# A change to a kernel

A Trainium2 kernel in raw Bass for eight cores. Each change is traced through the code before it is run; then its result is given, and at the end why.

## The inputs

From the reference program:

~~~python
kernel_name = 'mk_seq_postln_d1_jaxref_1024_f1c22a'
~~~

The reference program's inputs, by name, type and shape, before any split over the cores:

~~~text
L0_attn_src: float32 [2, 8192, 1024]
L0_attn_ln1_g: float32 [1024]
L0_attn_ln1_b: float32 [1024]
L0_attn_ln2_g: float32 [1024]
L0_attn_ln2_b: float32 [1024]
L0_attn_W1: float32 [1024, 4096]
L0_attn_b1: float32 [4096]
L0_attn_W2: float32 [4096, 1024]
L0_attn_b2: float32 [1024]
L0_ffn_Wg: float32 [8, 1024]
L0_ffn_bg: float32 [8]
L0_ffn_w1: float32 [8, 2048, 1024]
L0_ffn_w2: float32 [8, 1024, 1024]
~~~

## The kernel

This version passes the check below. Parts that the changes do not touch are left out, as marked.

~~~python
import numpy as np
import ml_dtypes
import concourse.bass as bass
import concourse.mybir as mybir
from concourse.bass_utils import run_bass_kernel_spmd
F32 = mybir.dt.float32
BF16 = mybir.dt.bfloat16
I32 = mybir.dt.int32
U32 = mybir.dt.uint32
AF = mybir.ActivationFunctionType
ALU = mybir.AluOpType
AX = mybir.AxisListType
NCORES = 8
T = 2048
HALO = 256
TH = T + 2 * HALO
D = 1024
DC = 8
H = 16
S = 8192
DFF = 4096
NHC = DFF // 128
NT = T // 128
NKT = TH // 128
# ... lines 25 to 27 left out
LN_EPS = 1e-5
# ... lines 29 to 41 left out
SBUF_END = 229376 - 64
class Ctr:
    def __init__(self, nc, name):
        self.h = nc.alloc_semaphore(name)
        self.n = 0
    def inc(self, instr, k=1):
        instr.then_inc(self.h, k)
        self.n += k
        return (self.h, self.n)
    def now(self):
        return (self.h, self.n)
class Bump:
    def __init__(self, lo, hi):
        self.at, self.hi = lo, hi
    def take(self, nbytes):
        o = (self.at + 31) // 32 * 32
        self.at = o + nbytes
        assert self.at <= self.hi, (self.at, self.hi)
        return o
class Builder:
# ... lines 62 to 64 left out
        self.te, self.ve, self.se, self.sy, self.ge = nc.tensor, nc.vector, nc.scalar, nc.sync, nc.gpsimd
# ... lines 66 to 75 left out
    def wait(self, eng, *toks):
        for tok in toks:
            if tok is None:
                continue
            h, n = tok
            key = (eng.engine, id(h))
            if self.seen.get(key, 0) >= n:
                continue
            self.seen[key] = n
            eng.wait_ge(h, n)
    def dram(self):
        nc = self.nc
        def ext(name, shape, dt=F32):
            return nc.dram_tensor(name, shape, dt, kind="ExternalInput").ap()
        self.d_srcP = ext("srcP", [TH, D])
# ... lines 91 to 104 left out
        self.d_y = nc.dram_tensor("y_d", [T, D], F32, kind="Internal").ap()
        self.d_acc = nc.dram_tensor("acc_d", [T, D], F32, kind="Internal").ap()
        self.d_pw1 = nc.dram_tensor("pw1_d", [len(PRE), 128, DC, MDFF], BF16, kind="Internal").ap()
        self.d_pw2 = nc.dram_tensor("pw2_d", [len(PRE), 128, DC, D], BF16, kind="Internal").ap()
        self.d_xg = nc.dram_tensor("xg_d", [NSLOT, ROW // 2], I32, kind="Internal").ap()
    def sbuf(self):
        nc = self.nc
        def at(name, shape, dt, off):
            return nc.alloc_sbuf_tensor_at(name, shape, dt, offset=off).ap()
# ... lines 114 to 117 left out
        self.IDENT = con("ident_s", [128, 128], BF16)
# ... lines 119 to 126 left out
        self.VONES = con("vones_s", [128, NKT], BF16)
        self.CTALL = con("ctall_s", [128, NT, E], F32)
        self.NEGM = con("negm_s", [128, 1], F32)
        self.MROW = con("mrow_s", [128, 1], F32)
# ... lines 131 to 137 left out
        self.ST = [con(f"st{k}_s", [128, 12], F32) for k in range(4)]
        self.MV = [con(f"mv{k}_s", [128, 2], F32) for k in range(4)]
        self.VE = [con(f"vee{k}_s", [128, 1], F32) for k in range(4)]
        self.RS = [con(f"rs{k}_s", [128, 1], F32) for k in range(4)]
# ... lines 142 to 156 left out
        g["sl"] = con("g_sl", [128, E], F32)
        g["so"] = con("g_so", [128, 2, E], F32)
        g["sf"] = con("g_sf", [128, 2], F32)
# ... lines 160 to 162 left out
        RO = W2O + 65536
        self.W1 = at("w1_s", [128, DC, DFF], BF16, W1O)
        self.W2 = at("w2_s", [128, NHC, D], BF16, W2O)
        nb = Bump(RO, SBUF_END)
        u01 = nb.take(2 * 4096)
        g1o = nb.take(4096)
        b1o = nb.take(4096)
        self.G1 = at("g1_s", [128, D], F32, g1o)
        self.B1 = at("b1_s", [128, D], F32, b1o)
        self.UBF = at("ubf", [128, D], BF16, nb.take(2048))
        RA = nb.at
# ... lines 174 to 203 stand in the diff
        self.XT = [at(f"xt{k}", [128, DC, CAP], BF16, w.take(DC * CAP * 2)) for k in range(2)]
        self.AB = at("ab", [128, DC, CAP], BF16, w.take(DC * CAP * 2))
        c = Bump(RO, SBUF_END)
        self.XGI = [at(f"xgs{k}", [128, CT, ROW // 2], I32, c.take(CT * ROW * 2)) for k in range(2)]
        self.GA = [at(f"ga{k}", [128, D], F32, c.take(4096)) for k in range(8)]
        self.OS = [at(f"os{k}", [128, D], F32, c.take(4096)) for k in range(NOS)]
        self.SG = [at(f"sg{k}", [128, CAP], BF16, x.take(CAP * 2)) for k, x in enumerate((w, c))]
# ... lines 211 to 213 left out
        self.FX = at("fx", [128, 4, D], BF16, f.take(8192))
        self.FY = at("fy", [128, 4, D], F32, f.take(16384))
        self.FXT = at("fxt", [128, DC, 512], BF16, f.take(8192))
        self.FA = at("fa", [128, DC, 512], BF16, f.take(8192))
        self.FSG = at("fsg", [128, 512], BF16, f.take(1024))
        self.FO = at("fo", [128, D], F32, f.take(4096))
        self.PS = nc.alloc_psum_tensor("ps", [128, 8, 512], F32).ap()
        self.PSB = self.PS.bitcast(BF16)
    def sems(self):
        nc = self.nc
# ... lines 224 to 236 stand in the diff
        self.cAC = [Ctr(nc, f"c_ac{k}") for k in range(4)]
        self.cSB = [Ctr(nc, f"c_sb{k}") for k in range(2)]
        self.cXI = Ctr(nc, "c_xi")
        self.cSC = [Ctr(nc, f"c_sc{k}") for k in range(2)]
        self.cE1 = [Ctr(nc, f"c_e1{k}") for k in range(2)]
        self.cE2 = [Ctr(nc, f"c_e2{k}") for k in range(2)]
        self.cD1 = [Ctr(nc, f"c_d1{k}") for k in range(2)]
        self.cD2 = [Ctr(nc, f"c_d2{k}") for k in range(2)]
        self.cXG = [Ctr(nc, f"c_xg{k}") for k in range(2)]
        self.cGA = [Ctr(nc, f"c_ga{k}") for k in range(8)]
        self.cGS = [Ctr(nc, f"c_gs{k}") for k in range(8)]
        self.cOS = [Ctr(nc, f"c_os{k}") for k in range(NOS)]
# ... lines 249 to 254 left out
    def stats(self, k, src):
        ve, sV = self.ve, self.sV
        ve.bn_stats(self.ST[k][:, 0:6], src[:, 0:512])
        self.wait(ve, sV.inc(ve.bn_stats(self.ST[k][:, 6:12], src[:, 512:1024])))
        self.wait(ve, sV.inc(ve.bn_aggr(self.MV[k], self.ST[k])))
        return sV.inc(ve.tensor_scalar_add(self.VE[k], self.MV[k][:, 1:2], LN_EPS))
# ... lines 261 to 290 stand in the diff
            self.w1_tok = self.cW1.inc(self.ge.dma_start(out=self.W1[:, i, :], in_=r[:, i, :]), 16)
# ... lines 292 to 373 stand in the diff
                if (j, hf) == (0, 1):
                    self.wait(te, t_e4)
                mm = te.matmul(PS[:, b0 + col // 512, col % 512:col % 512 + 128],
                               self.SRCB[64 * hf:64 * hf + 64, (i + j) % 7, hp, :],
                               self.SRCB[64 * hf:64 * hf + 64, (i + 2) % 7, hp, :],
                               start=True, stop=True)
                if t_e4 is None:
                    t_e4 = sT.inc(mm)
            t_qk[n] = sT.inc(mm)
        def ex(n):
            b0 = 3 * (n % 2)
            self.wait(se, t_qk[n])
            if n >= 4:
                self.wait(se, t_pv[n - 4])
# ... lines 388 to 410 stand in the diff
            v_mk[n] = sV.inc(ve.tensor_mul(e, e, tri))
        def group(n):
            i, hp = divmod(n, 8)
            return 3 * i + hp // 3
        def pv(n):
            i, hp = divmod(n, 8)
# ... lines 417 to 429 stand in the diff
                c0 = 130 * (hp % 3) + 65 * hf
                for j in range(5):
                    mm = te.matmul(PS[:, bank, c0:c0 + 65],
                                   ES[:, n % 4, 640 * hf + 128 * j:640 * hf + 128 * j + 128],
                                   self.VTOK[:, (i + j) % 7, hp, 65 * hf:65 * hf + 65],
                                   start=(j == 0), stop=(j == 4))
            t_pv[n] = sT.inc(mm)
        def load_consts():
            for out, in_ in ((self.SUT, self.d_sut), (self.B1T, self.d_b1T), (self.MISC, self.d_misc),
                             (self.WG, self.d_wgT.rearrange("(c p) e -> p c e", p=128)),
                             (self.BG, self.d_bg.broadcast_to([128, E]))):
                self.c2_tok = self.cG1.inc(sy.dma_start(out=out, in_=in_), 16)
            self.cG1.inc(sy.dma_start(out=self.G1, in_=self.d_rows[0:1, :].broadcast_to([128, D])), 16)
            self.g1_tok = self.cG1.inc(sy.dma_start(out=self.B1, in_=self.d_rows[1:2, :].broadcast_to([128, D])), 16)
        def evict(n):
            i, hp = divmod(n, 8)
            if hp not in (2, 5, 7):
                return
            g = group(n)
            bank, k = 6 + g % 2, g % 2
            h0 = 6 * (hp // 3)
            nh = 6 if hp != 7 else 4
            base, pairs = PS.offset + 512 * bank, nh // 2
            sums = bass.AP(PS.tensor, base, [[4096, 128], [130, pairs], [129, 2]])
            vals = bass.AP(PS.tensor, base + 1, [[4096, 128], [130, pairs], [64, 2], [1, 64]])
            rd = self.RD[k][:, 0:nh].rearrange("p (c h) -> p c h", h=2)
            self.wait(ve, t_pv[n])
            self.wait(ve, sV.inc(ve.reciprocal(rd, sums)))
# ... lines 458 to 510 stand in the diff
                    self.prep_ut(t, self.vt_tok[NKT - 1], bank=2 - t)
        self.t_attn = t_pv[NU - 1]
        self.s_attn = s_ex[NU - 1]
        self.v_attn = sV.now()
    def load_u(self, t, *free):
        sy = self.sy
        self.wait(sy, self.ys_tok[t], *free)
        self.u_tok[t] = self.cU[t % 4].inc(sy.dma_start(out=self.U[t % 4], in_=self.d_y[128 * t:128 * t + 128, :]), 16)
    def load_sb(self, t, *free):
        sy = self.sy
        self.wait(sy, *free)
        self.sbl_tok[t] = self.cSB[t % 2].inc(
            sy.dma_start(out=self.SB[t % 2], in_=self.d_srcP[HALO + 128 * t:HALO + 128 * t + 128, :]), 16)
    def add_sb(self, t):
# ... lines 525 to 545 stand in the diff
        if bank == 3:
            self.wait(te, self.x_bank3)
        mm = None
        for dc in range(DC):
            mm = te.matmul(self.PSB[:, bank, 128 * dc:128 * dc + 128], src[:, 128 * dc:128 * dc + 128], self.IDENT,
                           is_transpose=True, start=True, stop=True)
        return self.sT.inc(mm)
    def prep_ut(self, t, *free, bank=3):
        se = self.se
        self.t_ut[t] = self.transpose8(self.UBF1 if t == 1 else self.UBF, self.s_ub[t], bank=bank)
        self.wait(se, self.t_ut[t], *free)
        c = 128 * (t % 2)
        self.s_ut[t] = self.sS.inc(
            se.copy(self.UT[:, :, c:c + 128], self.PSB[:, bank, :].rearrange("p (c n) -> p c n", c=DC)))
        if bank == 3:
            self.x_bank3 = self.s_ut[t]
    def post(self, t):
        ve, se, sy, sV = self.ve, self.se, self.sy, self.sV
        k, u = 2 + t % 2, self.U[t % 4]
        b = 4 + 2 * (t % 2)
        self.wait(ve, self.t_f2[t], self.s_ub[t])
        self.v_f2[t] = sV.inc(ve.tensor_add(u, u, self.PS[:, b:b + 2, :].rearrange("p b n -> p (b n)")))
        self.wait(ve, self.v_f2[t])
        p = self.rstd(k, self.stats(k, u))
        self.wait(ve, sV.inc(ve.scalar_tensor_tensor(u, u, self.MV[k][:, 0:1], self.G2, ALU.subtract, ALU.mult)))
        self.wait(ve, p, self.v_sba[t])
        self.v_sb[t] = sV.inc(ve.scalar_tensor_tensor(u, u, self.RS[k], self.SB[t % 2], ALU.mult, ALU.add))
        self.wait(ve, self.v_sb[t])
        p = self.rstd(k, self.stats(k, u))
        self.wait(ve, p)
        self.v_x1[t] = sV.inc(ve.tensor_scalar(u, u, self.MV[k][:, 0:1], self.RS[k], ALU.subtract, ALU.mult))
        self.wait(sy, self.v_x1[t])
        self.ac_tok[t] = self.cAC[t % 4].inc(sy.dma_start(out=self.d_acc[128 * t:128 * t + 128, :], in_=u), 16)
        if t + 2 < NT:
            self.load_sb(t + 2, self.v_sb[t])
    def hi_cast(self, t):
        se = self.se
        self.wait(se, self.v_x1[t], self.sc_tok.get(t - 2), self.xi_tok if t % 2 else None)
        self.s_hi[t] = self.sS.inc(se.copy(self.HI[t % 2][:, 0:D], self.U[t % 4]))
    def low(self, t):
        ve = self.ve
        self.wait(ve, self.s_hi[t], self.t_lo.get(t - 1))
        self.v_lo[t] = self.sV.inc(ve.tensor_sub(self.LO, self.U[t % 4], self.HI[t % 2][:, 0:D]))
    def gate_hi(self, t):
        se = self.se
        tok = self.transpose8(self.HI[t % 2], self.s_hi[t])
        self.wait(se, tok, self.t_glo.get(t - 1))
        self.x_bank3 = self.s_ht[t] = self.sS.inc(
            se.copy(self.HT, self.PSB[:, 3, :].rearrange("p (c n) -> p c n", c=DC)))
    def gate_lo(self, t):
        te, se = self.te, self.se
        self.wait(te, self.s_ht[t], self.v_cum.get(t - 1))
        mm = None
# ... lines 599 to 602 left out
        self.wait(se, tok, t_h)
        self.x_bank3 = self.s_lt[t] = self.sS.inc(
            se.copy(self.HT, self.PSB[:, 3, :].rearrange("p (c n) -> p c n", c=DC)))
    def gate_mm(self, t):
        te, ve, se, sV = self.te, self.ve, self.se, self.sV
        g, PS = self.G, self.PS
        self.wait(te, self.s_lt[t])
        mm = None
# ... lines 611 to 622 left out
        s_ex = self.sS.inc(se.activation(g["ex"], g["df"], AF.Exp))
# ... lines 624 to 627 left out
        sV.inc(ve.tensor_tensor(g["mm"][:, 0:1], g["ixf"][:, 0:1], g["ixf"][:, 1:2], ALU.min))
        w(ve.tensor_tensor(g["mm"][:, 1:2], g["ixf"][:, 0:1], g["ixf"][:, 1:2], ALU.max))
# ... lines 630 to 632 left out
        self.wait(ve, self.sc_tok.get(t - 2), self.xi_tok if t % 2 else self.v_hi0)
        sV.inc(ve.tensor_scalar(hii[:, W_F:W_F + 16].rearrange("p (a e) -> p a e", a=2), g["ohm"],
                                self.MISC[:, 32 + t:33 + t], BIG, ALU.mult, ALU.add))
        sV.inc(ve.tensor_scalar(hii[:, W_T:W_T + 1], self.MISC[:, 32 + t:33 + t], BIG, None, ALU.add))
        self.wait(ve, s_ex)
# ... lines 638 to 640 left out
        w(ve.tensor_mul(g["ow"], g["oh"], g["w"].unsqueeze(2).broadcast_to([128, 2, E])))
# ... lines 642 to 644 left out
    def gate_cnt(self, t):
        te, ve, ge, sV = self.te, self.ve, self.ge, self.sV
        g, PS = self.G, self.PS
# ... lines 648 to 651 left out
        t_c = self.sT.inc(te.matmul(PS[:, 2, 24:32], self.ONESB, g["ind"], start=False, stop=True,
                                    skip_group_check=True))
        self.wait(ve, t_c)
        w(ve.tensor_add(g["sl"], PS[:, 2, 16:24], self.BASEC))
        self.v_cum[t] = sV.inc(ve.tensor_add(self.BASEC, PS[:, 2, 24:32], self.BASEC))
        w(ve.tensor_mul(g["so"], g["oh"], g["sl"].unsqueeze(1).broadcast_to([128, 2, E])))
        w(ve.tensor_reduce(g["sf"], g["so"], AX.X, ALU.add))
        v_si = sV.inc(ve.tensor_copy(self.SI[t % 2], g["sf"]))
# ... lines 660 to 664 left out
    def ffn(self):
        te, ve, se, sy, ge = self.te, self.ve, self.se, self.sy, self.ge
        sT, sV, sS = self.sT, self.sV, self.sS
        self.sbl_tok, self.v_sba, self.t_f2 = {}, {}, {}
        self.v_f2, self.v_sb, self.v_x1, self.ac_tok, self.s_hi, self.v_lo = {}, {}, {}, {}, {}, {}
        self.t_lo, self.s_ht, self.s_lt, self.t_glo, self.v_ind, self.v_cum, self.sc_tok = {}, {}, {}, {}, {}, {}, {}
        self.x_bank3 = self.s_attn
        after_a = (self.t_attn, self.s_attn, self.v_attn)
        last_ys = tuple(self.ys_tok[i] for i in range(NT - 3, NT))
# ... lines 674 to 687 stand in the diff
        sV.inc(ve.memset(self.HII[1][:, 0:W_F], 0))
        v_in = sV.inc(ve.memset(self.HII[1][:, W_F:ROW // 2], int(BIG)))
        self.wait(ve, self.c2_tok)
        ve.tensor_copy(self.BASEC, self.MISC[:, 24:32])
        self.wait(ve, sV.inc(ve.tensor_copy(self.WGC[:, :, 0:E], self.WG)))
        sV.inc(ve.scalar_tensor_tensor(self.WGC[:, :, E:2 * E], self.WGC[:, :, 0:E], -1.0, self.WG,
                                       ALU.mult, ALU.add))
        lo = self.LO[0:3, :]
        self.wait(ve, self.cB2.now())
        for k in range(3):
            self.wait(ve, sV.inc(ve.tensor_copy(lo, self.B2F)))
            m = self.MISC[0:3, 16 + k:17 + k]
            if k == 0:
                sV.inc(ve.tensor_scalar(self.B2R, lo, m, None, ALU.mult))
            else:
                sV.inc(ve.scalar_tensor_tensor(self.B2R, lo, m, self.B2R, ALU.mult, ALU.add))
            self.wait(ve, sV.inc(ve.tensor_sub(self.B2F, self.B2F, lo)))
        v_b2 = sV.now()
        self.load_u(3, v_b2)
        def clear_lists():
            self.wait(se, v_in)
# ... lines 709 to 716 stand in the diff
        for b in range(NB):
            ta, tb = 2 * b, 2 * b + 1
            pa, pb = ta - 2, tb - 2
            na, nb = ta + 2, tb + 2
            more = b + 1 < NB
            self.wait(te, self.s_ut[ta], self.s_ut[tb])
            for hc in range(NHC):
                n = b * NHC + hc
                bank = n % 2
                if n >= 2:
                    self.wait(te, s_h[n - 2])
                mm = None
                for dc in range(DC):
                    mm = te.matmul(self.PS[:, bank, 0:256], self.W1[:, dc, 128 * hc:128 * hc + 128], self.UT[:, dc, :],
                                   start=(dc == 0), stop=(dc == DC - 1))
                t1 = sT.inc(mm)
                self.wait(se, t1)
# ... lines 734 to 740 stand in the diff
                        self.post(pb)
                    if hc == 1:
                        self.gate_hi(pa)
                    if hc == 4:
                        self.gate_lo(pa)
                    if hc == 10:
                        self.gate_mm(pa)
                    if hc == 12:
                        self.hi_cast(pb)
                    if hc == 14:
                        self.gate_cnt(pa)
                        self.low(pb)
                    if hc == 15:
                        self.gate_hi(pb)
                    if hc == 18:
                        self.gate_lo(pb)
                    if hc == 21:
                        self.gate_mm(pb)
                    if hc == 25:
                        self.gate_cnt(pb)
                    if hc == 28:
                        self.add_sb(ta)
                        self.add_sb(tb)
                    if hc == 26:
                        for go in precast[2 * b - 2:2 * b]:
                            go()
                    if more and hc == 2:
                        self.load_u(na, self.ac_tok[pa], self.s_hi[pa], self.v_lo[pa])
# ... lines 769 to 790 stand in the diff
                    if more and k == 0:
                        if hc == 2:
# ... lines 793 to 800 stand in the diff
                            self.prep_ut(nb)
                    if k == 1:
                        if hc == 22:
                            self.hi_cast(ta)
                            self.low(ta)
                        if not more and hc == 25:
                            self.gate_hi(ta)
                        if not more and hc == 28:
                            self.gate_lo(ta)
                self.t_f2[t] = sT.inc(mm)
# ... lines 811 to 821 left out
    def early_expert_loads(self):
        self.e1_tok, self.e2_tok = {}, {}
        for go in self.load_w1e(0, self.t_f1end):
            go()
    def precast_list(self):
        ge = self.ge
        def part(x, w, lo, hi):
            def go():
                src, dst = ((self.d_mw1, self.d_pw1), (self.d_mw2, self.d_pw2))[w]
                self.pw_tok[x] = self.cPW[x].inc(ge.dma_start(
                    out=dst[x][:, lo:hi, :],
                    in_=src[PRE[x]].rearrange("(c p) n -> p c n", p=128)[:, lo:hi, :]), 16)
            return go
# ... lines 835 to 839 left out
    def moe_entry(self):
        nc = self.nc
        te, ve, se, sy, ge = self.te, self.ve, self.se, self.sy, self.ge
        sV = self.sV
        g = self.G
        self.preload_set("silu_and_others")
        self.wait(ve, sV.now())
        self.wait(ve, sV.inc(ve.tensor_sub(g["sl"], self.BASEC, self.MISC[:, 24:32])))
        self.wait(ve, sV.inc(ve.tensor_reduce(g["df"], g["sl"], AX.X, ALU.max)))
        v_fl = sV.inc(ve.tensor_scalar(self.FLAG, g["df"], float(CAP), None, ALU.is_gt))
        for eng in (te, ve, se, sy, ge):
            self.wait(eng, v_fl)
# ... lines 852 to 858 left out
    def load_w1e(self, e, *free):
        if e in PRE:
            self.wait(self.sy, self.pw_tok[PRE.index(e)], *free)
# ... lines 862 to 864 left out
        def part(c):
            def go():
                self.wait(self.ge, *free)
                self.e1_tok[e] = self.cD1[e % 2].inc(self.ge.dma_start(
                    out=self.W1E[e % 2][:, c:c + 2, :],
                    in_=self.d_mw1[e].rearrange("(c p) n -> p c n", p=128)[:, c:c + 2, :]), 16)
            return go
        return [part(c) for c in (0, 2, 4, 6)]
    def load_w2e(self, e, *free):
        if e in PRE:
            self.wait(self.sy, self.pw_tok[PRE.index(e)], *free)
# ... lines 876 to 878 left out
        self.wait(self.ge, *free)
        self.e2_tok[e] = self.cD2[e % 2].inc(self.ge.dma_start(
            out=self.W2E[e % 2], in_=self.d_mw2[e].rearrange("(c p) n -> p c n", p=128)), 16)
    def sparse(self):
        te, ve, se, sy, ge = self.te, self.ve, self.se, self.sy, self.ge
        sT, sV, sS, sP = self.sT, self.sV, self.sS, self.sP
        PS, PSB = self.PS, self.PSB
# ... lines 886 to 889 left out
        def load_xg(e, *free):
            self.wait(sy, *free)
# ... lines 892 to 906 left out
        na = nb = 0
        def transposes(e, t):
# ... lines 909 to 911 left out
            bank = 4 + 2 * r
# ... lines 913 to 922 left out
            xt, src = self.XT[e % 2][:, :, 128 * t:128 * t + 128], PSB[:, bank, :].rearrange("p (c n) -> p c n", c=DC)
# ... lines 924 to 933 left out
        s_sg, v_a = {}, {}
        pend = []
        for e in range(E):
            k = e % 2
            for t in range(CT):
                gi = CT * e + t
                sl = gi % 8
# ... lines 941 to 943 left out
                if gi >= 8:
                    self.wait(ge, gs_tok[gi - 8], v_o.get(gi - 8))
# ... lines 946 to 952 left out
            for j in range(DC):
# ... lines 954 to 972 left out
                if n >= 2:
                    self.wait(se, v_a[n - 2])
# ... lines 975 to 987 left out
            for t in range(CT):
                gi = CT * e + t
                sl = gi % 8
# ... lines 991 to 995 left out
                for f in range(DC):
                    self.wait(te, v_a[DC * e + f])
# ... lines 998 to 1015 left out
                if e > 0:
                    q = gi % 4
                    p_r = self.rstd(q, self.stats(q, ga))
                    def finish(gi=gi, sl=sl, q=q, p_r=p_r, k=k, t=t, e=e):
                        o = gi % NOS
                        self.wait(ve, p_r, os_tok.get(gi - NOS))
# ... lines 1022 to 1039 left out
        for c in self.cOS:
            self.wait(ge, c.now())
        for c in self.cGS:
            self.wait(ge, c.now())
    def dense(self):
        nc = self.nc
        te, ve, se, sy, ge = self.te, self.ve, self.se, self.sy, self.ge
        fT, fV, fS, fP = (Ctr(nc, "f_" + x) for x in "tvsp")
        fD, fO = Ctr(nc, "f_d"), Ctr(nc, "f_o")
        PS, PSB = self.PS, self.PSB
# ... lines 1050 to 1052 left out
        for eng in (te, ve, se, sy, ge):
            self.wait(eng, *end_b)
# ... lines 1055 to 1057 left out
        for c in range(4):
            rows = self.d_acc[512 * c:512 * c + 512, :].rearrange("(t p) n -> p t n", p=128)
            self.wait(ge, t_end, v_end, o_tok)
            fD.inc(ge.dma_start(out=self.FX, in_=rows), 16)
            self.wait(ge, fD.now())
            d_x = fD.inc(ge.dma_start(out=self.FY, in_=rows), 16)
            self.wait(te, d_x)
            for t in range(4):
                if t:
                    self.wait(te, fS.now())
# ... lines 1068 to 1074 left out
            self.wait(te, fS.now())
            for e in range(E):
                self.wait(ge, t_end, v_end, d_x)
                fD.inc(ge.dma_start(out=W1E, in_=self.d_mw1[e].rearrange("(c p) n -> p c n", p=128)), 16)
                self.wait(ge, fD.now())
                d_w = fD.inc(ge.dma_start(out=W2E, in_=self.d_mw2[e].rearrange("(c p) n -> p c n", p=128)), 16)
                self.wait(te, d_w, v_end)
                for j in range(DC):
                    if j:
                        self.wait(te, fV.now())
# ... lines 1085 to 1091 left out
                    if j:
                        self.wait(se, fV.now())
# ... lines 1094 to 1096 left out
                self.wait(te, fV.now())
                for t in range(4):
                    if t:
                        self.wait(te, fV.now())
# ... lines 1101 to 1112 left out
            for t in range(4):
                y = self.FY[:, t, :]
                fV.inc(ve.bn_stats(self.ST[0][:, 0:6], y[:, 0:512]))
                self.wait(ve, fV.inc(ve.bn_stats(self.ST[0][:, 6:12], y[:, 512:1024])))
                self.wait(ve, fV.inc(ve.bn_aggr(self.MV[0], self.ST[0])))
                self.wait(ge, fV.inc(ve.tensor_scalar_add(self.VE[0], self.MV[0][:, 1:2], LN_EPS)))
# ... lines 1119 to 1129 left out
def make_inputs(core, X):
    bf = ml_dtypes.bfloat16
    b, t0 = core // 4, 2048 * (core % 4)
    src = np.asarray(X["L0_attn_src"][b], np.float32)
    pad = np.zeros((TH, D), np.float32)
    lo, hi = max(0, t0 - HALO), min(S, t0 + T + HALO)
# ... lines 1136 to 1164 left out
def kernel(**inputs):
# ... lines 1166 to 1169 left out
    for c in range(NCORES):
        b, t0 = c // 4, 2048 * (c % 4)
        out[b, t0:t0 + T] = np.asarray(res.results[c]["out"])
    return out
~~~

## The check

Each version is built for the chip and then run in the instruction-level simulator with its race detector on. The run must end, and the outputs must be finite and agree with the reference within bounds. A version can fail by a data race, a semaphore race, a deadlock, NaN or inf, wrong values, a read of memory that it has not written, or a refusal by the build. The simulator fills memory that was never written with NaN and refuses most reads of bytes that still belong to an earlier tile. The race detector takes semaphore waits and drains, with what follows from them, as order. Queue order serves between TensorE's matmuls and transposes, except in the row-tile case below; on another engine it does not order a compute instruction's write after an earlier compute instruction's read, whatever the distance. It also counts as data races, when nothing orders them, two engines on one PSUM bank and 32-partition quadrant, reads included; two matmuls from different row tiles of one tiling mode into one bank and quadrant; and two Pool instructions in which different Q7 cores both read or both write the same 16 partitions, the cores being counted from each operand's start partition. A wait on an engine's compute instruction covers its earlier compute instructions. Most reads of SBUF or PSUM bytes last written under another tensor's name are refused, padding included.

## Change 1, to the kernel above

~~~diff
--- before.py
+++ after.py
@@ -174,30 +174,34 @@
         a = Bump(RA, SBUF_END)
         self.SRCB = at("srcb", [128, 7, DC, 128], BF16, a.take(7 * 2048))
         self.VTOK = at("vtok", [128, 7, 8, 130], BF16, a.take(7 * 2080))
-        self.SF = at("sf", [128, 6, D], F32, a.take(6 * 4096))
+        sfo = a.take(7 * 4096)
+        self.SF = at("sf", [128, 7, D], F32, sfo)
         x = Bump(W2O + 49152, W2O + 65536)
         self.ES = at("es", [128, 4, 1280], BF16, x.take(4 * 2560))
         self.TMP = at("tmpa", [128, 2, 384], F32, x.take(2 * 1536))
         self.ONESF = at("onesf_s", [1, 128], F32, x.take(512))
         self.IDENTF = at("identf_s", [128, 128], F32, x.take(512))
         b = Bump(RA, SBUF_END)
-        u23 = b.take(2 * 4096)
-        self.U = [at("u0", [128, D], F32, u01), at("u1", [128, D], F32, u01 + 4096),
-                  at("u2", [128, D], F32, u23), at("u3", [128, D], F32, u23 + 4096)]
         self.HQ = at("hq", [128, NHC, 256], BF16, b.take(16384))
-        self.G2 = at("g2_s", [128, D], F32, b.take(4096))
-        self.B2F = at("b2f_s", [3, D], F32, u23 + 4096)
-        self.B2L = at("b2l_s", [128, D], F32, b.take(4096))
-        self.SB = [at(f"sb{k}", [128, D], F32, b.take(4096)) for k in range(2)]
+        u3 = b.take(4096)
+        self.B2F = at("b2f_s", [3, D], F32, u3)
         self.HII = [at(f"hi{k}", [128, ROW // 2], I32, b.take(ROW * 2)) for k in range(2)]
         self.HI = [x.bitcast(BF16) for x in self.HII]
         self.LO = at("lo", [128, D], BF16, b.take(2048))
-        assert b.at >= RA + 7 * 2048 + 7 * 2080 + 4 * 4096
+        self.G2 = at("g2_s", [128, D], F32, b.take(4096))
+        self.B2L = at("b2l_s", [128, D], F32, b.take(4096))
+        self.SB = [at(f"sb{k}", [128, D], F32, b.take(4096)) for k in range(2)]
+        assert u3 + 4096 + 2 * 2176 + 2048 <= sfo and b.at <= sfo + 4 * 4096
+        b.at = sfo + 4 * 4096
         self.UT = at("ut", [128, DC, 256], BF16, b.take(4096))
+        u2 = b.take(4096)
+        self.U = [at("u0", [128, D], F32, u01), at("u1", [128, D], F32, u01 + 4096),
+                  at("u2", [128, D], F32, u2), at("u3", [128, D], F32, u3)]
         hto = b.take(2048)
         self.HT = at("ht", [128, DC, 128], BF16, hto)
         self.UBF1 = at("ubf1", [128, D], BF16, hto)
         self.B2R = at("b2r_s", [3, D], BF16, b.take(2048))
+        assert b.at == sfo + 7 * 4096
         self.W1E = [at(f"w1e{k}", [128, DC, MDFF], BF16, W1O + 32768 * k) for k in range(2)]
         self.W2E = [at(f"w2e{k}", [128, DC, D], BF16, W2O + 16384 * k) for k in range(2)]
         w = Bump(W2O + 32768, W2O + 65536)
@@ -224,13 +228,13 @@
         self.sT, self.sV, self.sS, self.sP = (Ctr(nc, "s_" + x) for x in "tvsp")
         self.cC = Ctr(nc, "c_const")
         self.cI = Ctr(nc, "c_ident")
-        self.cFa, self.cFb = Ctr(nc, "c_fa"), Ctr(nc, "c_fb")
+        self.cF = [Ctr(nc, f"c_f{k}") for k in range(3)]
         self.cB2 = Ctr(nc, "c_b2")
         self.cPW = [Ctr(nc, f"c_pw{k}") for k in range(len(PRE))]
-        self.cSF = [Ctr(nc, f"c_sf{k}") for k in range(6)]
+        self.cSF = [Ctr(nc, f"c_sf{k}") for k in range(7)]
         self.cYS = [Ctr(nc, f"c_ys{k}") for k in range(3)]
         self.cW1 = Ctr(nc, "c_w1")
-        self.cW2 = Ctr(nc, "c_w2")
+        self.cW2 = [Ctr(nc, f"c_w2{k}") for k in range(3)]
         self.cG1 = Ctr(nc, "c_g1")
         self.cG2 = Ctr(nc, "c_g2")
         self.cU = [Ctr(nc, f"c_u{k}") for k in range(4)]
@@ -261,30 +265,32 @@
     def rstd(self, k, v_ve):
         self.wait(self.ge, v_ve)
         return self.sP.inc(self.ge.tensor_tensor(self.RS[k], self.VE[k], self.MH, ALU.pow))
-    def key_blocks(self, kt, hp, n, bank, col):
+    def key_blocks(self, kts, hp, n, bank, col):
         mm = None
-        for j in range(n):
-            mm = self.te.matmul(self.PSB[:, bank, col + 128 * j:col + 128 * j + 128],
-                                self.VTOK[:, kt % 7, hp + j, 1:129], self.IDENT,
-                                is_transpose=True, start=True, stop=True)
+        for x, kt in enumerate(kts):
+            for j in range(n):
+                c = col + 128 * (n * x + j)
+                mm = self.te.matmul(self.PSB[:, bank, c:c + 128], self.VTOK[:, kt % 7, hp + j, 1:129], self.IDENT,
+                                    is_transpose=True, start=True, stop=True)
         return self.sT.inc(mm)
-    def key_copy(self, eng, ctr, kt, hp, n, bank, col, *toks):
+    def key_copy(self, eng, ctr, kts, hp, n, bank, col, *toks):
         self.wait(eng, *toks)
-        dst = self.SRCB[:, kt % 7, hp:hp + n, :]
-        src = self.PSB[:, bank, col:col + 128 * n].rearrange("p (c k) -> p c k", c=n)
+        k = len(kts)
+        dst = self.SRCB[:, kts[0] % 7:kts[0] % 7 + k, hp:hp + n, :]
+        src = self.PSB[:, bank, col:col + 128 * n * k].rearrange("p (k c n) -> p k c n", k=k, c=n)
         return ctr.inc(eng.tensor_copy(dst, src) if eng is self.ve else eng.copy(dst, src))
     def load_sf(self, kt, *free):
         sy = self.sy
         self.wait(sy, *free)
-        self.sf_tok[kt] = self.cSF[kt % 6].inc(
-            sy.dma_start(out=self.SF[:, (kt + 4) % 6], in_=self.d_srcP[128 * kt:128 * kt + 128, :]), 16)
+        self.sf_tok[kt] = self.cSF[kt % 7].inc(
+            sy.dma_start(out=self.SF[:, kt % 7], in_=self.d_srcP[128 * kt:128 * kt + 128, :]), 16)
     def build_v(self, kt, *free):
         ge, sl = self.ge, kt % 7
         self.wait(ge, *free)
         self.wait(ge, self.sf_tok[kt], self.v_const)
         ge.tensor_copy(self.VTOK[:, sl, :, 0:130:129], self.VONES[:, kt:kt + 1].unsqueeze(1).broadcast_to([128, 8, 2]))
         self.vt_tok[kt] = self.sP.inc(ge.tensor_copy(
-            self.VTOK[:, sl, :, 1:129], self.SF[:, (kt + 4) % 6].rearrange("p (c n) -> p c n", c=8)))
+            self.VTOK[:, sl, :, 1:129], self.SF[:, kt % 7].rearrange("p (c n) -> p c n", c=8)))
     def load_w(self, i):
         if i < 8:
             r = self.d_w1.rearrange("(c p) n -> p c n", p=128)
@@ -292,82 +298,100 @@
         else:
             j = 4 * (i - 8)
             r = self.d_w2.rearrange("(c p) n -> p c n", p=128)
-            self.w2_tok = self.cW2.inc(self.ge.dma_start(out=self.W2[:, j:j + 4, :], in_=r[:, j:j + 4, :]), 16)
+            g = max(0, i - 13)
+            self.w2_tok[g] = self.cW2[g].inc(self.ge.dma_start(out=self.W2[:, j:j + 4, :], in_=r[:, j:j + 4, :]), 16)
     def prologue(self):
         te, ve, se, sy, ge = self.te, self.ve, self.se, self.sy, self.ge
-        self.k_tok, self.sf_tok, self.vt_tok = {}, {}, {}
+        self.k_tok, self.sf_tok, self.vt_tok, self.w2_tok = {}, {}, {}, {}
+        rows = self.d_srcP[0:640, :].rearrange("(k p) n -> p k n", p=128)
+        PARTS = ((0, 2), (2, 4), (4, 8))
+        def load_part(x):
+            lo, hi = (128 * h for h in PARTS[x])
+            return self.cF[x].inc(sy.dma_start(out=self.SF[:, 0:5, lo:hi], in_=rows[:, :, lo:hi]), 16)
+        d_f = [load_part(0)]
         v_ident = self.cI.inc(sy.dma_start(out=self.IDENT, in_=self.d_ident), 16)
+        d_f.append(load_part(1))
         self.cC.inc(sy.dma_start(out=self.VONES, in_=self.d_vones), 16)
         self.v_const = self.cC.inc(sy.dma_start(out=self.TRI, in_=self.d_tri), 16)
-        rows = self.d_srcP[0:640, :].rearrange("(k p) n -> p k n", p=128)
-        for c, lo in ((self.cFa, 0), (self.cFb, 512)):
-            c.inc(sy.dma_start(out=self.SF[:, 4:6, lo:lo + 512], in_=rows[:, 0:2, lo:lo + 512]), 16)
-            c.inc(sy.dma_start(out=self.SF[:, 0:3, lo:lo + 512], in_=rows[:, 2:5, lo:lo + 512]), 16)
+        d_f.append(load_part(2))
         for kt in range(5):
-            self.sf_tok[kt] = self.cFb.now()
-        self.load_sf(5)
-        self.wait(ge, self.v_const)
-        for kt in range(5):
-            ge.tensor_copy(self.VTOK[:, kt, :, 0:130:129], self.VONES[:, kt:kt + 1].unsqueeze(1).broadcast_to([128, 8, 2]))
-        for half, c in ((0, self.cFa), (1, self.cFb)):
-            self.wait(ge, c.now())
-            for kt in range(5):
-                tok = self.sP.inc(ge.tensor_copy(
-                    self.VTOK[:, kt, 4 * half:4 * half + 4, 1:129],
-                    self.SF[:, (kt + 4) % 6, 512 * half:512 * half + 512].rearrange("p (c n) -> p c n", c=4)))
-                if half:
-                    self.vt_tok[kt] = tok
-            if half == 0:
-                self.va_tok = tok
-        for kt in (6, 7):
-            self.load_sf(kt, self.vt_tok[kt - 6])
+            self.sf_tok[kt] = d_f[2]
+        for kt in (5, 6):
+            self.load_sf(kt)
+        def cast(eng, ctr, x, k0, k1):
+            h0, h1 = PARTS[x]
+            self.wait(eng, d_f[x])
+            return ctr.inc(eng.tensor_copy(
+                self.VTOK[:, k0:k1, h0:h1, 1:129],
+                self.SF[:, k0:k1, 128 * h0:128 * h1].rearrange("p k (c n) -> p k c n", n=128)))
         ve.memset(self.ONESF, 1.0)
         ve.memset(self.ONESB, 1.0)
         ve.memset(self.MH, -0.5)
         ve.memzero(self.CZ)
         ve.memset(self.CO, 1.0)
+        v_a = cast(ve, self.sV, 0, 0, 3)
+        p_a = cast(ge, self.sP, 0, 3, 5)
         self.wait(ve, v_ident)
         v_id = self.sV.inc(ve.tensor_copy(self.IDENTF, self.IDENT))
         self.preload_set("exp_and_others")
-        self.wait(te, self.va_tok, v_ident)
-        t_k = [self.key_blocks(kt, 0, 4, kt, 0) for kt in range(5)]
-        self.k_half = [self.key_copy(*((ve, self.sV) if kt % 2 else (se, self.sS)), kt, 0, 4, kt, 0, t_k[kt])
-                       for kt in range(5)]
-        self.wait(te, *self.k_half)
-        t = self.sT.inc(te.matmul(self.PS[:, 0, :], self.SRCB[0:64, 2, 0, :], self.SRCB[0:64, 0:4, 0, :],
+        p_b = cast(ge, self.sP, 1, 0, 5)
+        self.wait(ge, self.v_const)
+        p_one = self.sP.inc(ge.tensor_copy(self.VTOK[:, 0:5, :, 0:130:129],
+                                           self.VONES[:, 0:5].unsqueeze(2).unsqueeze(3).broadcast_to([128, 5, 8, 2])))
+        self.va_tok = (v_a, p_one)
+        for kt in range(5):
+            self.vt_tok[kt] = cast(ge, self.sP, 2, kt, kt + 1)
+        for kt in (7, 8):
+            self.load_sf(kt, self.vt_tok[kt - 7])
+        self.build_v(5)
+        self.wait(te, v_a, v_ident)
+        t0 = self.key_blocks((0, 1, 2), 0, 2, 0, 0)
+        self.wait(te, p_a)
+        t1 = self.key_blocks((3, 4), 0, 2, 1, 0)
+        k_a = (self.key_copy(se, self.sS, (0, 1, 2), 0, 2, 0, 0, t0), self.key_copy(ve, self.sV, (3, 4), 0, 2, 1, 0, t1))
+        self.wait(te, *k_a)
+        t = self.sT.inc(te.matmul(self.PS[:, 5, :], self.SRCB[0:64, 2, 0, :], self.SRCB[0:64, 0:4, 0, :],
                                   start=True, stop=True))
+        self.wait(te, p_b)
+        t0 = self.key_blocks((0, 1, 2), 2, 2, 6, 0)
+        t1 = self.key_blocks((3, 4), 2, 2, 7, 0)
         self.wait(ve, t)
-        v = self.sV.inc(ve.tensor_reduce(self.MROW, self.PS[:, 0, :], AX.X, ALU.max))
-        self.wait(te, v, v_id)
-        t = self.sT.inc(te.matmul(self.PS[0:1, 1, 0:128], self.MROW, self.IDENTF, is_transpose=True,
-                                  start=True, stop=True))
-        self.wait(ve, t)
-        v = self.sV.inc(ve.tensor_reduce(self.MROW[0:1, :], self.PS[0:1, 1, 0:128], AX.X, ALU.max))
-        self.wait(te, v)
-        t = self.sT.inc(te.matmul(self.PS[:, 1, 0:1], self.ONESF, self.MROW[0:1, :], start=True, stop=True))
-        self.wait(ve, t)
-        self.v_negm = self.sV.inc(ve.tensor_scalar(self.NEGM, self.PS[:, 1, 0:1], -1.0, 24.0, ALU.mult, ALU.add))
+        v_m = self.sV.inc(ve.tensor_reduce(self.MROW, self.PS[:, 5, :], AX.X, ALU.max))
+        self.k_b = (self.key_copy(se, self.sS, (0, 1, 2), 2, 2, 6, 0, t0),
+                    self.key_copy(ve, self.sV, (3, 4), 2, 2, 7, 0, t1))
+        def offset():
+            self.wait(te, v_m, v_id)
+            t = self.sT.inc(te.matmul(self.PS[0:1, 5, 0:128], self.MROW, self.IDENTF, is_transpose=True,
+                                      start=True, stop=True))
+            self.wait(ve, t)
+            v = self.sV.inc(ve.tensor_reduce(self.MROW[0:1, :], self.PS[0:1, 5, 0:128], AX.X, ALU.max))
+            self.wait(te, v)
+            t = self.sT.inc(te.matmul(self.PS[:, 5, 0:1], self.ONESF, self.MROW[0:1, :], start=True, stop=True))
+            self.wait(ve, t)
+            return self.sV.inc(ve.tensor_scalar(self.NEGM, self.PS[:, 5, 0:1], -1.0, 24.0, ALU.mult, ALU.add))
+        self.offset = offset
     def attention(self):
         te, ve, se, sy, ge = self.te, self.ve, self.se, self.sy, self.ge
-        sT, sV, sS = self.sT, self.sV, self.sS
-        PS, PSB, ES = self.PS, self.PSB, self.ES
+        sT, sV, sS, sP = self.sT, self.sV, self.sS, self.sP
+        PS, ES = self.PS, self.ES
         NU = NT * 8
         t_qk, t_pv, s_ex, v_mk, v_ev, t_kb, v_kc = {}, {}, {}, {}, {}, {}, {}
-        self.wait(se, self.v_negm)
         self.wait(ve, self.v_const)
-        self.wait(te, self.v_negm)
         tri = self.TRI.unsqueeze(1).broadcast_to([128, 2, 2, 128])
         def qk(n):
             i, hp = divmod(n, 8)
             b0 = 3 * (n % 2)
-            if i > 0 or hp == 4:
-                self.wait(te, *(self.k_tok[i + j] for j in range(5)))
+            if i == 0 and hp in (2, 4):
+                self.wait(te, *(self.k_b if hp == 2 else self.k_c))
+            if i > 0:
+                self.wait(te, self.k_tok[i + 4, hp])
             if n >= 2:
                 self.wait(te, s_ex[n - 2], v_kc.get(n - 2))
             kt = i + 5
-            if kt < NKT and 3 <= hp < 7:
+            nk = (0 if hp < 4 else 2) if i == 0 else 1
+            if kt < NKT and nk:
                 self.wait(te, self.vt_tok[kt])
-                t_kb[n] = self.key_blocks(kt, 2 * (hp - 3), 2, b0 + 1, 256)
+                t_kb[n] = nk, self.key_blocks((kt,), 2 * hp - 8 if i == 0 else hp, nk, b0 + 1, 256)
             mm = t_e4 = None
             for j, hf in ((4, 0), (1, 1), (0, 0), (2, 1), (1, 0), (3, 1), (2, 0), (4, 1), (3, 0), (0, 1)):
                 col = 896 * hf + 128 * j
@@ -388,23 +412,19 @@
             src = bass.AP(PS.tensor, PS.offset + 512 * b0, [[4096, 128], [896, 2], [1, 640]])
             s_ex[n] = sS.inc(se.activation(ES[:, n % 4, :].rearrange("p (h k) -> p h k", h=2), src, AF.Exp,
                                            bias=self.NEGM))
-        def second_halves():
-            self.wait(te, self.vt_tok[4])
-            for kts, bank, eng, ctr in (((0, 1), 7, se, sS), ((2, 3), 6, ve, sV), ((4,), 7, se, sS)):
-                if kts == (4,):
-                    self.wait(te, self.k_tok[0])
-                t = [self.key_blocks(kt, 4, 4, bank, 512 * (kt % 2)) for kt in kts][-1]
-                self.wait(eng, t)
-                dst = self.SRCB[:, kts[0]:kts[0] + len(kts), 4:8, :]
-                src = PSB[:, bank, 0:512 * len(kts)].rearrange("p (k c n) -> p k c n", k=len(kts), c=4)
-                tok = ctr.inc(eng.tensor_copy(dst, src) if eng is ve else eng.copy(dst, src))
-                for kt in kts:
-                    self.k_tok[kt] = tok
+        def second_half(x):
+            kts = ((0, 1), (2, 3), (4,))[x]
+            self.wait(te, self.vt_tok[4], *(self.k_b if x == 0 else self.k_c))
+            t = self.key_blocks(kts, 4, 4, 7, 0)
+            self.k_c = (self.key_copy(ve, sV, kts, 4, 4, 7, 0, t),)
         def key_part(n):
             if n in t_kb:
                 i, hp = divmod(n, 8)
-                v_kc[n] = self.key_copy(ve, sV, i + 5, 2 * (hp - 3), 2, 3 * (n % 2) + 1, 256, t_kb[n], s_ex[n])
-                self.k_tok[i + 5] = v_kc[n]
+                nk, tok = t_kb[n]
+                h0 = 2 * hp - 8 if i == 0 else hp
+                v_kc[n] = self.key_copy(ve, sV, (i + 5,), h0, nk, 3 * (n % 2) + 1, 256, tok, s_ex[n])
+                for h in range(h0, h0 + nk):
+                    self.k_tok[i + 5, h] = v_kc[n]
         def mask(n):
             self.wait(ve, s_ex[n])
             e = bass.AP(ES.tensor, ES.offset + (n % 4) * 1280, [[5120, 128], [640, 2], [512, 2], [1, 128]])
@@ -417,13 +437,13 @@
             g = group(n)
             bank = 6 + g % 2
             if i == 0 and hp == 0:
-                self.wait(te, self.va_tok)
+                self.wait(te, *self.va_tok, *self.k_b)
             if i > 0 or hp == 4:
-                self.wait(te, *(self.vt_tok[i + j] for j in range(5)))
+                self.wait(te, self.vt_tok[i + 4])
             if hp % 3 == 0 and g >= 2:
                 self.wait(te, v_ev[g - 2])
-            if i == 0:
-                self.wait(te, self.k_tok[3], self.k_tok[4] if g == 1 else None)
+            if g == 1:
+                self.wait(te, *self.k_c)
             self.wait(te, v_mk[n])
             mm = None
             for hf in range(2):
@@ -458,53 +478,57 @@
             tmp = self.TMP[:, k, 0:64 * nh].rearrange("p (c h d) -> p c h d", h=2, d=64)
             v_ev[g] = sV.inc(ve.tensor_mul(tmp, vals, rd.unsqueeze(3).broadcast_to([128, pairs, 2, 64])))
             self.wait(ve, v_ev[g], self.sf_tok[i + 2], self.vt_tok[i + 2])
-            y = self.SF[:, i % 6, 64 * h0:64 * (h0 + nh)]
+            y = self.SF[:, (i + 2) % 7, 64 * h0:64 * (h0 + nh)]
             v = sV.inc(ve.tensor_add(y, y, self.TMP[:, k, 0:64 * nh]))
             if hp == 7:
                 self.wait(sy, v)
                 self.ys_tok[i] = self.cYS[i % 3].inc(
-                    sy.dma_start(out=self.d_y[128 * i:128 * i + 128, :], in_=self.SF[:, i % 6]), 16)
+                    sy.dma_start(out=self.d_y[128 * i:128 * i + 128, :], in_=self.SF[:, (i + 2) % 7]), 16)
                 if i == 0:
                     load_consts()
-                if i >= 1 and i + 7 < NKT:
-                    self.load_sf(i + 7, self.ys_tok[i - 1])
+                if i >= 1 and i + 8 < NKT:
+                    self.load_sf(i + 8, self.ys_tok[i - 1])
                 if i in (3, 4):
                     self.load_u(i - 3)
+                if i == 13:
+                    self.load_u(2, self.vt_tok[NKT - 1])
         self.ys_tok = {}
         self.u_tok, self.p_r1, self.v_u, self.s_ub, self.t_ut, self.s_ut = {}, {}, {}, {}, {}, {}
         self.x_bank3 = None
-        for n in range(NU + 4):
+        prep = {}
+        for t in (0, 1):
+            for x, go in enumerate(self.prep_steps(t)):
+                prep[NU - 44 + 16 * t + 3 * x] = go
+        for n in range(NU + 3):
+            if n in (2, 3, 4):
+                second_half(n - 2)
             if n < NU:
-                qk(n)
+                if n != 1:
+                    qk(n)
+                if n == 0:
+                    v_negm = self.offset()
+                    self.wait(te, v_negm)
+                    self.wait(se, v_negm)
+                    qk(1)
                 ex(n)
-            if n == 1:
-                second_halves()
             if 0 <= n - 1 < NU:
                 key_part(n - 1)
                 mask(n - 1)
             if 0 <= n - 2 < NU:
                 pv(n - 2)
-            if 0 <= n - 4 < NU:
-                evict(n - 4)
-            if n % 8 == 0 and n < NU and n // 8 + 5 < NKT:
+            if 0 <= n - 3 < NU:
+                evict(n - 3)
+            if n in prep:
+                prep[n]()
+            if n % 8 == 2 and n < NU and n // 8 + 6 < NKT:
                 i = n // 8
-                self.build_v(i + 5, t_pv[8 * (i - 1) - 1] if i >= 2 else None)
-            if n % 8 == 3 and n < NU:
-                i = n // 8
-                if i < 12:
-                    self.load_w(i)
-                elif i >= 14:
-                    self.load_w(i - 2)
-            if n == NU - 24:
-                self.prep_stats(0)
-                self.prep_affine(0)
-            if n == NU - 16:
-                self.prep_stats(1)
-                self.prep_affine(1)
-            if n == NU - 8:
-                self.prep_cast(0)
+                self.build_v(i + 6, t_pv[8 * i - 1] if i >= 1 else None)
+            if n % 8 == 3 and n // 8 < 14:
+                self.load_w(n // 8)
+            if n == NU - 10:
+                self.prep_cast(0, ge, sP)
             if n == NU - 4:
-                self.prep_cast(1)
+                self.prep_cast(1, ge, sP, self.ys_tok[11])
             if n == NU:
                 self.wait(te, s_ex[NU - 2])
                 for t in (0, 1):
@@ -525,21 +549,31 @@
         ve = self.ve
         self.wait(ve, self.sbl_tok[t], self.g2_tok)
         self.v_sba[t] = self.sV.inc(ve.tensor_add(self.SB[t % 2], self.SB[t % 2], self.B2L))
-    def prep_stats(self, t):
-        self.wait(self.ve, self.u_tok[t])
-        k = t % 2
-        self.p_r1[t] = self.rstd(k, self.stats(k, self.U[t % 4]))
-    def prep_affine(self, t):
-        ve, se, ge, sV = self.ve, self.se, self.ge, self.sV
+    def prep_steps(self, t):
+        ve, sV = self.ve, self.sV
         k, u = t % 2, self.U[t % 4]
-        self.wait(ve, self.g1_tok)
-        self.wait(ve, sV.inc(ve.scalar_tensor_tensor(u, u, self.MV[k][:, 0:1], self.G1, ALU.subtract, ALU.mult)))
-        self.wait(ve, self.p_r1[t])
-        self.v_u[t] = sV.inc(ve.scalar_tensor_tensor(u, u, self.RS[k], self.B1, ALU.mult, ALU.add))
-    def prep_cast(self, t):
-        se = self.se
-        self.wait(se, self.v_u[t], self.t_ut.get(t - 1), self.vt_tok[NKT - 1])
-        self.s_ub[t] = self.sS.inc(se.copy(self.UBF1 if t == 1 else self.UBF, self.U[t % 4]))
+        def half(x):
+            self.wait(ve, self.u_tok[t])
+            self.v_bs = sV.inc(ve.bn_stats(self.ST[k][:, 6 * x:6 * x + 6], u[:, 512 * x:512 * x + 512]))
+        def moments():
+            self.wait(ve, self.v_bs)
+            self.wait(ve, sV.inc(ve.bn_aggr(self.MV[k], self.ST[k])))
+            self.p_r1[t] = self.rstd(k, sV.inc(ve.tensor_scalar_add(self.VE[k], self.MV[k][:, 1:2], LN_EPS)))
+        def centre():
+            self.wait(ve, self.g1_tok)
+            self.v_c1 = sV.inc(ve.scalar_tensor_tensor(u, u, self.MV[k][:, 0:1], self.G1, ALU.subtract, ALU.mult))
+        def scale():
+            self.wait(ve, self.v_c1, self.p_r1[t])
+            self.v_u[t] = sV.inc(ve.scalar_tensor_tensor(u, u, self.RS[k], self.B1, ALU.mult, ALU.add))
+        return [lambda: half(0), lambda: half(1), moments, centre, scale]
+    def prep(self, t):
+        for go in self.prep_steps(t):
+            go()
+    def prep_cast(self, t, eng=None, ctr=None, *free):
+        eng, ctr = eng or self.se, ctr or self.sS
+        self.wait(eng, self.v_u[t], self.t_ut.get(t - 1), self.vt_tok[NKT - 1], *free)
+        dst, src = self.UBF1 if t == 1 else self.UBF, self.U[t % 4]
+        self.s_ub[t] = ctr.inc(eng.copy(dst, src) if eng is self.se else eng.tensor_copy(dst, src))
     def transpose8(self, src, *toks, bank=3):
         te = self.te
         self.wait(te, *toks)
@@ -674,14 +708,15 @@
         self.wait(se, self.t_attn, self.c2_tok)
         self.wait(ge, *after_a)
         for e in (ve, sy):
-            self.wait(e, *after_a, *last_ys)
+            self.wait(e, *after_a)
         self.load_w(14)
         self.load_w(15)
         self.cB2.inc(sy.dma_start(out=self.B2F, in_=self.d_rows[4:5, :].broadcast_to([3, D])), 16)
+        for e in (ve, sy):
+            self.wait(e, *last_ys)
+        self.load_sb(0)
         for o, r in ((self.G2, 2), (self.B2L, 3)):
             self.g2_tok = self.cG2.inc(sy.dma_start(out=o, in_=self.d_rows[r:r + 1, :].broadcast_to([128, D])), 16)
-        self.load_u(2)
-        self.load_sb(0)
         self.load_sb(1)
         sV.inc(ve.memset(self.HII[0], 0))
         self.v_hi0 = sV.now()
@@ -709,8 +744,6 @@
             self.xi_tok = self.cXI.inc(se.dma_start(
                 out=self.d_xg.rearrange("(t p) c -> p t c", p=128),
                 in_=self.HII[1].unsqueeze(1).broadcast_to([128, NSLOT // 128, ROW // 2])), 16)
-        self.add_sb(0)
-        self.add_sb(1)
         self.wait(te, self.w1_tok)
         precast = self.precast_list()
         s_h = {}
@@ -734,7 +767,7 @@
                 s_h[n] = sS.inc(se.activation(self.HQ[:, hc, :], self.PS[:, bank, 0:256], AF.Relu,
                                               bias=self.B1T[:, hc:hc + 1]))
                 self.t_f1end = t1
-                if b == 0 and hc == 8:
+                if b == 0 and hc == 26:
                     clear_lists()
                 if b > 0:
                     if hc == 0:
@@ -769,22 +802,24 @@
                     if more and hc == 15:
                         self.load_u(nb, self.ac_tok[pb], self.s_hi[pb], self.v_lo[pb])
                 if more and hc == 22:
-                    self.prep_stats(na)
-                    self.prep_affine(na)
-            self.wait(te, self.w2_tok, v_b2, self.v_attn)
+                    self.prep(na)
+            self.wait(te, self.w2_tok[0], v_b2, self.v_attn)
             if not more:
                 self.early_expert_loads()
             for k, t in enumerate((ta, tb)):
                 if t >= 2:
                     self.wait(te, self.v_f2[t - 2])
                 if k == 1:
+                    if b == 0:
+                        self.add_sb(0)
+                        self.add_sb(1)
                     self.post(ta)
                 for hf in range(2):
                     te.matmul(self.PS[:, 4 + 2 * k + hf, :], self.ONESB[0:3, :], self.B2R[:, 512 * hf:512 * hf + 512],
                               start=True, stop=False)
                 mm = None
                 for hc in range(NHC):
-                    self.wait(te, s_h[b * NHC + hc])
+                    self.wait(te, s_h[b * NHC + hc], self.w2_tok[max(0, hc // 4 - 5)])
                     for hf in range(2):
                         mm = te.matmul(self.PS[:, 4 + 2 * k + hf, :], self.HQ[:, hc, 128 * k:128 * k + 128],
                                        self.W2[:, hc, 512 * hf:512 * hf + 512], start=False, stop=(hc == NHC - 1))
@@ -793,8 +828,7 @@
                             self.prep_cast(na)
                         if hc == 8:
                             self.prep_ut(na, self.t_f1end)
-                            self.prep_stats(nb)
-                            self.prep_affine(nb)
+                            self.prep(nb)
                         if hc == 20:
                             self.prep_cast(nb)
                         if hc == 27:
~~~

### Trace

1. Inventory, in diff order.
- `sbuf`: SF grows to seven slots at `sfo`; the phase-B overlay is re-laid (HQ, u3, HII, LO, G2, B2L, SB, UT, u2, HT/UBF1, B2R).
- `sems`: `cFa/cFb` become `cF[3]`; `cSF` has 7; `cW2` has 3.
- `key_blocks`/`key_copy` take a tuple of tiles; `load_sf`/`build_v` use slot `kt % 7`.
- `load_w`: `w2_tok` is split by `max(0, i - 13)`.
- `prologue`: three column parts of tiles 0..4; casts are split between VectorE (part 0, tiles 0..2) and Pool; key transposes go to banks 0, 1, 6, 7; the maximum uses bank 5; `offset` is deferred.
- `attention`: per-head `k_tok`, `second_half` on bank 7, evict lag 3, `load_sf(i + 8)`, `load_u(2)` at i = 13, a `prep` schedule, casts on Pool.
- `prep_*`: split into steps.
- `ffn`: waits and loads reordered, `add_sb` and `clear_lists` moved, `w2_tok` waited per hc.

2. Space and overlay. Relative to RA: SRCB 0..14336, VTOK 14336..28896, so `sfo` = 28896 and SF ends at 57568. HQ is 0..16384 and u3 16384..20480. With ROW*2 = 2176, as the assert suggests, HII ends at 24832 and LO at 26880. G2 is 26880..30976, B2L to 35072, SB to 43264, under `sfo + 16384` = 45280. UT then fills slot 4, u2 slot 5, HT/UBF1 and B2R slot 6, ending at 57568. Both layout asserts hold.

3. SF ring in the steady state. Row block i lives in tile i+2, slot `(i + 2) % 7`. Does `load_sf(i + 8, self.ys_tok[i - 1])` reuse the right slot? For i = 1, kt = 9 goes to slot 2, and ys 0 stored slot 2. For i = 11, kt = 19 goes to slot 5, and ys 10 stored tile 12, slot 5. It agrees. Tiles 0 and 1 are never y rows, and their slots are refilled by tiles 7 and 8 in the prologue, which is the next place to trace.

4. Prologue refill of slots 0 and 1. The readers of SF slot 0 are now:
- `v_a = cast(ve, self.sV, 0, 0, 3)`: VectorE reads `SF[:, 0:3, 0:256]`;
- `p_b = cast(ge, self.sP, 1, 0, 5)`: Pool reads columns 256..512;
- `self.vt_tok[kt] = cast(ge, self.sP, 2, kt, kt + 1)`: Pool reads columns 512..1024.
The refill is `for kt in (7, 8): self.load_sf(kt, self.vt_tok[kt - 7])`, and `load_sf` does `self.wait(sy, *free)` and then starts the DMA into `self.SF[:, kt % 7]`: slot 0 for 7, slot 1 for 8, all 1024 columns.

5. Does `vt_tok[0]` cover `v_a`? It is an increment of `sP` by Pool, so it covers Pool's earlier p_a, p_b and p_one. Pool's waits before it are `d_f[0]`, `d_f[1]`, `self.v_const` and `d_f[2]`, every one a DMA semaphore. None waits on `sV`. The sync queue between the first loads and `load_sf(7)` has no other wait: the part loads, IDENT, VONES, TRI and `load_sf(5)`, `load_sf(6)` have no `free` tokens. So neither Pool nor sync ever learns that VectorE finished `v_a` before the write into slot 0 is issued.

6. Could order arrive another way? `v_a` is waited by TensorE (`self.wait(te, v_a, v_ident)`), whose tokens go to ScalarE and VectorE, and not to Pool or sync in this stretch. `va_tok` containing `v_a` is waited by TensorE in `pv`. The later sync waits come after the refill in sync's order. The Trainium skill's architecture page says engines run in parallel and synchronise only through semaphores, so a DMA write to `SF[:, 0, 0:256]` and VectorE's read of the same bytes have no order. The same holds for tile 8 against slot 1. In time, part 2 lands later than part 0, so the values would probably survive, but nothing enforces it; the detector counts order, not likelihood.

7. Does slot 2 share the fault? Tile 9 waits for ys 0, whose add follows VectorE's wait on `t1`; TensorE had waited for `v_a`. That one is ordered. The fault is confined to slots 0 and 1.

8. Key copies and banks. Banks 0 and 1 are read by ScalarE and VectorE, and `self.wait(te, *k_a)` precedes qk(0) on banks 0..2. Bank 5 carries the max; `offset` waits `v_m` and `v_id`, and TensorE waits `v_negm` before qk(1) on banks 3..5. qk(2) waits `k_b`. `second_half` on bank 7 waits `k_b` and then `k_c`; pv's group 1, also on bank 7, waits `k_c`. No collision shows.

9. Deadlock. At n = 0, TensorE issues qk(0), then offset, then qk(1); ScalarE waits `v_negm` before ex(0), and `v_negm` needs nothing from ex(0). At n = 4, `second_half(2)` is issued before qk(4) waits `k_c`. Heads 0..7 of tile 5 are made at hp 4..7 of i = 0, and `key_part(7)` runs at n = 8 after qk(8), which needs `k_tok[4, 0 + ...]`: here the key is `k_tok[i + 4, hp]` = `(5, 0)`, set by `key_part(4)` at n = 5. No cycle or missing key.

10. End of attention. `load_u(2, vt_tok[19])` runs at n = 114; build_v(19) was issued at n = 106. Slot 5's last reader is Pool's build, covered by that token, and its y row 10 was stored before tile 19 loaded. UBF1 in slot 6 waits `ys_tok[11]` (tile 13). UT in slot 4 waits for build 19, which covers build 18. These close.

11. FFN. G2 lies over VTOK and slot 0, whose last row is ys 12; ys 15 shares `cYS[0]`, so `last_ys` covers it. SB waits for the same tokens. W2 chunks at i = 14, 15 cover hc 24..27 and 28..31, matching `hc // 4 - 5` = 1 and 2. Sound.

12. Weighing. Space, banks, ring indices and waits elsewhere hold on the printed lines. The VectorE cast `v_a` was split off Pool, but the refill of slots 0 and 1 still waits only on Pool's token, so the DMA write is unordered against VectorE's read on every schedule. The forecast is that the race detector reports it in the prologue, before any wrong value could appear.

Verdict before the run: it fails with a data race (chance of passing: 7 in 100).

### Result

The version failed with a data race.

~~~text
RaceCondition: Single-core race (core 0)
WRITE(sf_108) without proper synchronization with prior op READ(sf_108) which is DVE instruction #6, but this WRITE is only synchronized with DVE instructions through #0. The current op is SDMA packets on HWDGE queue of SP (qSPDynamicHW) engines 0,1,2,3,4,5,6,7,8,9,10,11,12,13,14,15 (#8 on engine 0).
Prior Instruction I-174 : DVE TensorCopy out=[dt.bfloat16@vtok_107_set+1:[[7280, 128], [1040, 3], [130, 2], [1, 128]]] in=[dt.float32@sf_108_set:[[7168, 128], [1024, 3], [1, 256]]]  update:S[s_v]++1
Current Instruction I-191 :  SP DMACopy out=[dt.float32@sf_108_set:[[7168, 128], [1, 1024]]] in=[dt.float32@srcP_set+917504:[[1024, 128], [1, 1024]]] queue=qSPDynamicHW mode=Copy oob_is_err=True cce_op=AluOpType.bypass single_packet=False ant_dge_precooked=True  update:S[c_sf0]+=16
~~~

## Trying a fix

Steps 4 to 6 found this. DVE #6, I-174, is `v_a` reading SF slots 0 to 2; I-191 is the SP load with offset 917504 = 7 * 128 * 1024, tile 7 into slot 0. Both refills, tiles 7 and 8, need `v_a` beside Pool's token.

~~~diff
--- before.py
+++ after.py
@@ -343,5 +343,5 @@
             self.vt_tok[kt] = cast(ge, self.sP, 2, kt, kt + 1)
         for kt in (7, 8):
-            self.load_sf(kt, self.vt_tok[kt - 7])
+            self.load_sf(kt, self.vt_tok[kt - 7], v_a)
         self.build_v(5)
         self.wait(te, v_a, v_ident)
~~~

Sync now waits for the VectorE cast before it issues the tile 7 load, and queue order of the issue carries that wait to tile 8. The cast needs only `d_f[0]`, which sync issued earlier, so no cycle arises, and no count or space total changes. Slot 2 is already ordered through TensorE. The remaining risk is a second fault in the later attention or FFN overlays that this early race hid. Chance of passing: 86 in 100.

The patched version passed the check.

The run confirms that with `v_a` added the race is gone and no second fault shows; the patched version was not run on a chip. The patch cures the fault: sync waits for VectorE's read before either refill. It keeps the split cast and gives up only the overlap of these loads with an unfinished `v_a`. Slot 1's gap was never reported on its own, so its need for the token rests on the code.

## Why change 1 failed

The deciding rule comes from the check and the message: only waits and drains, and what follows from them, order two engines. The Trainium skill's architecture page likewise says that engines synchronise only through semaphores and calls unsynced access a real hazard.

In the passing kernel Pool alone cast from `SF`, so its token covered every reader of the two slots that the prologue refilled.

On a chip a late VectorE could read tile 7's rows; neither version was run on one.

The trace in hindsight. Step 5 decided it: Pool's waits are all on DMA semaphores, so `vt_tok[0]` says nothing about VectorE. Step 6 holds too, and rules out another route.

One slip stands in step 9: "needs `k_tok[4, 0 + ...]`". For n = 8, i = 1 and hp = 0, so the key is `(5, 0)`; the step itself goes on to that key, and its finding of no cycle holds.

The failing run confirms slot 0. Slot 1 follows by the same lines but is not named by the message. That the patched version passes the same check bears out the closing of the deadlock, bank and overlay doubts in steps 8 to 11.

To carry over. When part of a buffer's reading moves from one engine to another, check that every refill of that buffer is ordered after the reads of each engine; a token of one engine covers the reads of another only if the first had waited for them, directly or through the waits of a third engine.
